# A change to a kernel

A Trainium2 kernel in raw Bass. Each change is traced through the code before it is run; then its result is given, and at the end why.

## The inputs

From the reference program:

~~~python
kernel_name = 'mk_xattn_ffn_d2_seqx_r8_7acc7f'
~~~

The reference program's inputs, by name, type and shape:

~~~text
x: float32 [8, 256, 128]
ctx_1024: float32 [8, 256, 128]
mask_Bx16xS2_ik1: int32 [8, 16, 256]
L0_xattn_Wq: float32 [128, 128]
L0_xattn_bq: float32 [128]
L0_xattn_Wk: float32 [128, 128]
L0_xattn_bk: float32 [128]
L0_xattn_Wv: float32 [128, 128]
L0_xattn_bv: float32 [128]
L0_ffn_W_router: float32 [128, 8]
L0_ffn_b_router: float32 [8]
L0_ffn_W1: float32 [8, 128, 512]
L0_ffn_b1: float32 [8, 512]
L0_ffn_W2: float32 [8, 512, 128]
L0_ffn_b2: float32 [8, 128]
L1_xattn_w_q: float32 [1024, 128]
L1_xattn_w_k: float32 [1024, 128]
L1_xattn_w_v: float32 [1024, 128]
L1_xattn_w_o: float32 [128, 1024]
L1_ffn_W_gate: float32 [128, 8]
L1_ffn_Wg: float32 [8, 128, 352]
L1_ffn_Wu: float32 [8, 128, 352]
L1_ffn_Wd: float32 [8, 352, 128]
~~~

## The kernel

This version passes the check below. Parts that the changes do not touch are left out, as marked.

~~~python
from contextlib import ExitStack
import numpy as np
import concourse.bass as bass
import concourse.mybir as mybir
from concourse.alu_op_type import AluOpType as ALU
F32, F32R, BF16 = mybir.dt.float32, mybir.dt.float32r, mybir.dt.bfloat16
I32, U32 = mybir.dt.int32, mybir.dt.uint32
ACT = mybir.ActivationFunctionType
AX = mybir.AxisListType.X
P = 128
B, S, D, H = 8, 256, 128, 16
QT = S // P
T = B * S
TT = T // P
# ... lines 15 to 19 left out
E, TOPK = 8, 2
# ... lines 21 to 77 left out
def program(nc, a, out):
    xs = [nc.dram_tensor(f"dispatch{n}", (ROWS, PAY), F32, kind="Internal").ap() for n in range(2)]
    yc = [nc.dram_tensor(f"results{n}", (TOPK * T, D), F32, kind="Internal").ap() for n in range(2)]
    with ExitStack() as ctx:
        def sb(name, shape, dt=F32):
            return ctx.enter_context(nc.sbuf_tensor(name, shape, dt))
        ps = ctx.enter_context(nc.psum_tensor("ps", [P, 8, 512], F32))
# ... lines 85 to 89 left out
        wr = sb("wr", [P, 2, E])
# ... lines 91 to 97 left out
        ct = sb("ct", [P, 2, S])
        work = sb("work", [P, 17408])
        pay = sb("pay", [P, 2, QT, TOPK, PAY])
        xnt = sb("xnt", [P, S])
# ... lines 102 to 111 left out
        top = sb("top", [P, TT, 8])
        topi = sb("topi", [P, QT, 8], U32)
        hot = sb("hot", [P, QT, TOPK, E], BF16)
        hots = sb("hots", [P, QT, E], BF16)
        seen = sb("seen", [P, 2, E], BF16)
# ... lines 117 to 120 left out
        hp = sb("hp", [P, QT, TOPK, E])
        sloti = sb("sloti", [P, 2, QT, TOPK], U32)
# ... lines 123 to 128 left out
        before = sb("before", [1, NTILE])
# ... lines 130 to 143 left out
        def cstb(name):
            return cb[:, slice(*_b[name])]
# ... lines 146 to 164 left out
        pt0 = work[:, 2048:6144].rearrange("p (h n) -> p h n", h=8)
        ot0 = work[:, 6144:8192].rearrange("p (r g n) -> p r g n", r=2, g=G)
        w1p = ra[:, :].rearrange("p (w l n) -> p w l n", w=3, l=2)
        qt1 = work[:, 0:4096].rearrange("p (r m n) -> p r m n", r=2, m=M1)
        kt1 = work[:, 4096:8192].rearrange("p (r m n) -> p r m n", r=2, m=M1)
        v1 = work[:, 8192:12288].rearrange("p (r t n) -> p r t n", r=2, t=QT)
        p1 = work[:, 12288:13824].rearrange("p (r h n) -> p r h n", r=2, h=2)
        pt1 = work[:, 13824:15360].rearrange("p (r h n) -> p r h n", r=2, h=2)
        ot1 = work[:, 15360:17408].rearrange("p (m n) -> p m n", m=M1)
# ... lines 174 to 181 stand in the diff
            st_in0 st_in1 wqk_in wqk_hi he_pad wqk_split wup_split st_split w2_in wd_in
            cb_ready mask_clear mask_ones mask_ready half_set v0_clear v0_ready bias_chain bias_ready blank_set blank_ready slots_blank0 slots_blank1
            qk_chi v_evac a_psum a_max mt_psum qm_ready b_psum b_exp ot_psum o_rec o_mul mx_clear seen_set
            s_psum s_max s_nb s_exp s_rec s_norm pt_psum pt_evac v1_evac op_psum wl_hi wl_split up_in0 up_in1 up_hi up_lo fin_in0 fin_in1 fin_in2 fin_in3 fin_one fin_sum out_done
            passed_sp passed_ve passed_po ln0_stats rs0_ready ve_chain rs0_var""".split()
        twice = dict(ctx_in0=64, ctx_in1=64, ctx_hi=B, ctx_split=B, ln_stats0=0, ln_stats1=4 * B, rs_chain0=0, rs_chain1=B, rs_ready0=0, rs_ready1=B, xn_ready=B, xt_psum=B, x_hi=B, x_split=B,
                     qk_psum=4 * B, qk_ready=4 * B, v_psum=B, pv_psum=4 * B, pv_evac=2 * B, x_add=B,
                     pay_ready=B, pay_dest=2 * B, pay_copy=B, t2_psum=B, t2_evac=B, lg_psum=B, top_done=2 * B, idx_done=2 * B,
                     hot_done=B, hots_done=B, seen_done=2 * (B - 1), diff_done=1, exp_done=1, wts_den=1, wts_one=1, wts_done=1, pfx_psum=B,
                     hp_done=B, slot_ready=B, sent0=256, sent1=256, table=17, table_ready=1, ends_ready=1,
# ... lines 192 to 196 left out
        def after(l, name, count):
            return s[name], count + l * twice[name]
# ... lines 199 to 201 left out
        def no(b):
            return 2 * b[0] + b[1]
        def par(b):
            return b[1] % 2
        def half(b):
            return b[0] + b[1] // 2
        def off(b, d):
            return (b[0], b[1] + d)
# ... lines 210 to 213 left out
        def pipeline(prologue, body, epilogue):
            prologue()
            for k in range(B):
                body((0, k), k < B - 1, k > 0)
            epilogue((0, B - 1))
        def pieces(b):
            q0 = {0: 0, 5: 4, 6: 8, 7: 12}.get(no(b)) if isinstance(b[0], int) else None
            return [] if q0 is None else list(range(q0, q0 + 4))
        def piece_parts(q):
# ... lines 223 to 228 stand in the diff
        def batches(body):
            for k in range(-1, B + 1):
                body((0, k))
# ... lines 232 to 236 left out
        def _(sp):
            sp.dma_start(x_sb[:, 0:4, :], a["x"][0:4 * P, :].rearrange("(t p) d -> p t d", p=P)).then_inc(s["xa_in"], 16)
            sp.dma_start(cf[:, :], a["cf"]).then_inc(s["consts_in"], 16)
            sp.dma_start(brow, a["brow"].to_broadcast([3, NB])).then_inc(s["bias_in"], 16)
            sp.dma_start(ct[:, 0, :], a["ctxT"][:, 0:S]).then_inc(s["ctx_in0"], 16)
            sp.dma_start(cbi[:, :], a["cb"]).then_inc(s["cb_ready"], 16)
            sp.dma_start(wv0[:, :], a["wv0"]).then_inc(s["wv_in"], 16)
            sp.dma_start(ct[:, 1, :], a["ctxT"][:, S:2 * S]).then_inc(s["ctx_in1"], 16)
            sp.dma_start(x_sb[:, 4:TT, :], a["x"][4 * P:T, :].rearrange("(t p) d -> p t d", p=P)).then_inc(s["xb_in"], 16)
            sp.dma_start(wr[:, 0, :], a["wr0"]).then_inc(s["wr_in"], 16)
            sp.dma_start(wr[:, 1, :], a["wr1"]).then_inc(s["wr_in"], 16)
            sp.dma_start(b1t[:, :, :], a["b1t"]).then_inc(s["b1_in"], 16)
            sp.dma_start(b2_bc[:, :], a["b2"].to_broadcast([P, E * D])).then_inc(s["b2_in"], 16)
            sp.dma_start(wo1[:, :, :], a["wo1"]).then_inc(s["wo_in"], 16)
            sp.wait_ge(s["blank_ready"], 1)
            for l in range(2):
                sp.dma_start(xs[l][ROWS - P:ROWS, :], blank[:, :]).then_inc(s[f"slots_blank{l}"], 16)
            sp.dma_start(w_dn[:, :], a["w2"]).then_inc(s["w2_in"], 16)
            def context(l, c):
                sp.wait_ge(*after(l, "v_psum", (no(c) - 1) * (4 if l else 1)))
                sp.wait_ge(*after(l, "ctx_split", no(c) - 1))
                sp.dma_start(ct[:, par(c), :], a["ctxT"][:, no(c) * S:(no(c) + 1) * S]).then_inc(s[f"ctx_in{par(c)}"], 16)
            for k in range(2, B):
                context(0, (0, k))
            def tiles(l):
                sp.wait_ge(*after(l, "ends_ready", 1))
                for e in range(E):
                    row = sp.value_load(ends_i[0:1, l, e:e + 1], min_val=e * REGION, max_val=e * REGION + T)
                    sp.dma_start(xs[l][bass.ds(row, P), :], blank[:, :]).then_inc(s[f"slots_blank{l}"], 16)
                sp.wait_ge(s[f"slots_blank{l}"], 16 * (1 + E))
                sp.wait_ge(*after(l, "table_ready", 1))
                sp.wait_ge(*after(l, "sent0", 16 * QT * TOPK * B // 2))
                sp.wait_ge(*after(l, "sent1", 16 * QT * TOPK * B // 2))
                for t in range(NTILE):
                    k = t % 4
                    if t >= 4:
                        sp.wait_ge(*after(l, "e_x", t - 3))
                        sp.wait_ge(*after(l, "e_dst", t - 3))
                    row = sp.value_load(tile_row[0:1, l, t:t + 1], min_val=0, max_val=ROWS - P)
                    sp.dma_start(xt[:, k, :], xs[l][bass.ds(row, P), :]).then_inc(s[f"xe_in{k}"], 16)
            def results(l, c):
                for ch in range(TOPK):
                    src = yc[l][ch * T + no(c) * S:ch * T + (no(c) + 1) * S, :].rearrange("(t p) d -> p t d", p=P)
                    sp.dma_start(ybuf[:, par(c), ch, :, :], src).then_inc(s[f"y_in{par(c)}"], 16)
# ... lines 281 to 291 stand in the diff
                results(0, (0, k))
                context(1, (0, k))
            tiles(1)
            all_out(1)
            for q in range(4):
                for ch in range(TOPK):
                    src = yc[1][ch * T + q * T // 4:ch * T + (q + 1) * T // 4, :].rearrange("(t p) d -> p t d", p=P)
                    sp.dma_start(yfin[:, ch, q * TT // 4:(q + 1) * TT // 4, :], src).then_inc(s[f"fin_in{q}"], 16)
        @block.tensor
        def _(pe):
            m = ps[:, 7, :]
            def transpose_x(l, c, free):
                if free:
                    pe.wait_ge(*free)
                pe.wait_ge(*after(l, "xn_ready", no(c) + 1))
                for t in range(QT):
                    tr = pe.transpose(m[:, t * P:(t + 1) * P], xn[:, par(c), t, :], ident)
                tr.then_inc(s["xt_psum"], 1)
            def project0(c, u):
                w, gp = 1 - u % 2, u // 2
                if u == 0:
                    pe.wait_ge(*after(0, "x_split", no(c) + 1))
                    pe.wait_ge(*after(0, "ctx_split", no(c) + 1))
# ... lines 315 to 322 left out
                for gi in range(2):
# ... lines 324 to 327 left out
                    mm = pe.matmul(o, sel[:, g * P:(g + 1) * P], maskb[:, no(c), :], start=False, stop=True)
                mm.then_inc(s["qk_psum"], 1)
            def values0(c):
                pe.wait_ge(*after(0, "qk_ready", 4 * no(c) + 3))
                for t in range(QT):
                    o = ps[:, 4, t * P:(t + 1) * P]
                    pe.matmul(o, ct[:, par(c), t * P:(t + 1) * P], wv0[:, :], start=True, stop=False)
                    mm = pe.matmul(o, cstb("ones"), cstb("bv"), start=False, stop=True)
                mm.then_inc(s["v_psum"], 1)
# ... lines 337 to 366 left out
            def mix0(b, g):
# ... lines 368 to 374 left out
                for t in range(QT):
                    for j in range(HB):
                        h = HB * g + j
                        mm = pe.matmul(ps[32 * j:32 * j + 32, 6, (g % 2) * S:(g % 2 + 1) * S], v0[:, par(b), t, h, :],
                                       pt0[:, h % 8, t * S:(t + 1) * S], start=(t == 0), stop=(t == QT - 1),
                                       skip_group_check=True)
                mm.then_inc(s["pv_psum"], 1)
# ... lines 382 to 387 left out
            def transpose_t2(l, b, free):
                if free:
                    pe.wait_ge(*free)
                pe.wait_ge(*after(l, "pay_ready", no(b) + 1))
                for t in range(QT):
                    tr = pe.transpose(m[:, t * P:(t + 1) * P], pay[:, par(b), t, 0, 0:D], ident)
                tr.then_inc(s["t2_psum"], 1)
            def logits(l, b, free):
                if free:
# ... lines 397 to 406 stand in the diff
                    pe.wait_ge(*free)
                pe.wait_ge(*after(l, "hots_done", no(b) + 1))
                if l == 0 and no(b) == 0:
                    pe.wait_ge(s["seen_set"], 1)
# ... lines 411 to 422 stand in the diff
                mm.then_inc(s["pfx_psum"], 1)
            pe.wait_ge(s["consts_in"], 16)
            def body0(b):
                c, c2, d = off(b, 1), off(b, 2), off(b, -1)
                for n in range(H):
                    scores0(b, c, n)
                    if n == 0 and ahead(b, 0):
                        need(pe, *after(0, "hp_done", no(b) - 1))
# ... lines 431 to 435 left out
                    if n == 2 and ahead(b, -1):
                        if ahead(b, 0):
                            pe.wait_ge(s["qm_ready"], 2 * no(b) + 2)
                        else:
                            pe.wait_ge(*after(0, "hp_done", no(d)))
# ... lines 441 to 448 left out
                    if n == 9 and ahead(b, 1):
                        if ahead(b, 2):
                            pe.wait_ge(*after(0, "x_split", no(c2) + 1))
# ... lines 452 to 475 left out
            def experts(l):
# ... lines 477 to 479 left out
                pe.wait_ge(*after(l, "hp_done", B))
# ... lines 481 to 484 left out
                for t in range(NTILE + 3):
# ... lines 486 to 494 left out
                    if 0 <= u < NTILE:
# ... lines 496 to 498 left out
                        for half_ in range(2 if l else 1):
                            bank = 1 + 2 * (u % 2) + half_ if l else 1 + u % 2
                            for n, (i, j) in enumerate(((0, 0), (1, 0), (0, 1))):
                                w = w_up[:, bass.ds(e[u] * (ff * (4 if l else 2)) + (2 * half_ + j) * ff, ff)]
                                mm = pe.matmul(ps[:, bank, 0:ff], ex[:, u % 2, i, :], w, start=(n == 0), stop=(n == 2))
                        mm.then_inc(s["e_h"], 1)
# ... lines 505 to 516 left out
                    if u >= 0:
# ... lines 518 to 522 left out
                        for k in range(cc):
                            mm = pe.matmul(ps[:, 7, 0:D], ht[:, u % 2, k * P:(k + 1) * P],
                                           w_dn[:, bass.ds(e[u] * (cc * D) + k * D, D)], start=(k == 0), stop=(k == cc - 1))
# ... lines 526 to 536 stand in the diff
                                       hl[:, par(c), w, j, :], start=(n == 0), stop=(n == 2))
                mm.then_inc(s["qk_psum"], 1)
            def project1_after(c, u, free):
                if free:
                    pe.wait_ge(*free)
# ... lines 542 to 548 stand in the diff
                mm.then_inc(s["v_psum"], 1)
            def scores1(b, pp, first):
                if pp == 0:
                    pe.wait_ge(*after(1, "qk_ready", 8 * no(b) + 8))
                if not (first and pp < 2):
                    pe.wait_ge(s["s_exp"], 8 * no(b) + pp - 1)
                banks = [ps[:, 2 * (pp % 2) + e, :] for e in range(2)]
                head = [slice(64 * e, 64 * e + 64) for e in range(2)]
                for e in range(2):
                    pe.matmul(banks[e][:, 0:3 * P].rearrange("p (c n) -> p c n", c=3)[:, 0:3:2, :], cstb("ident"),
                              cstb("causal").rearrange("p (c n) -> p c n", c=2), start=True, stop=True,
                              skip_group_check=True)
# ... lines 561 to 567 left out
            def turn1(b, pp, first):
                n = 8 * no(b) + pp
                pe.wait_ge(s["s_norm"], n + 1)
                if not (first and pp == 0):
                    pe.wait_ge(s["pt_evac"], n)
                for e in range(2):
                    for k in range(3):
                        tr = pe.transpose(ps[:, 4 + e, k * P:(k + 1) * P], p1[:, pp % 2, e, k * P:(k + 1) * P], ident)
                tr.then_inc(s["pt_psum"], 1)
            def mix1(b, pp, first):
# ... lines 578 to 587 left out
                for e in range(2):
                    mm = pe.matmul(ps[64 * e:64 * e + 64, 6, c0 + P:c0 + S],
                                   v1[:, par(b), 1, (2 * pp + e) * DK1:(2 * pp + e + 1) * DK1],
                                   pt1[:, pp % 2, e, S:3 * P], start=False, stop=True, skip_group_check=True)
                mm.then_inc(s["pv_psum"], 1)
            def output1(b, free):
                pe.wait_ge(*free)
                pe.wait_ge(*after(1, "pv_evac", 4 * no(b) + 4))
                for t in range(QT):
                    for k in range(M1):
                        mm = pe.matmul(m[:, t * P:(t + 1) * P], ot1[:, k, t * P:(t + 1) * P], wo1[:, k, :],
                                       start=(k == 0), stop=(k == M1 - 1))
                mm.then_inc(s["op_psum"], 1)
# ... lines 601 to 603 left out
            def qk(c, u):
                return after(1, "qk_ready", 8 * no(c) + u)
            def vv(c, n):
# ... lines 607 to 617 stand in the diff
                c, d, d2 = off(b, 1), off(b, -1), off(b, -2)
# ... lines 619 to 652 stand in the diff
                            project1_after(c, 7, qk(c, 7))
# ... lines 654 to 674 stand in the diff
        def _(act):
            act.dma_start(stage[:, 0, :], a["wqk"]).then_inc(s["wqk_in"], 16)
            act.dma_start(maskraw, a["mask"]).then_inc(s["mask_in"], 16)
            m = ps[:, 7, :]
            def x_high(l, c):
                act.wait_ge(*after(l, "xt_psum", no(c) + 1))
                act.activation(hl[:, par(c), 0, 0, :], m[:, 0:S], ACT.Copy).then_inc(s["x_hi"], 1)
# ... lines 682 to 687 left out
            def values_out0(c):
                act.wait_ge(*after(0, "v_psum", no(c) + 1))
# ... lines 690 to 702 left out
            def t2_out(l, b):
                act.wait_ge(*after(l, "t2_psum", no(b) + 1))
                act.activation(xnt[:, :], m[:, 0:S], ACT.Copy).then_inc(s["t2_evac"], 1)
# ... lines 706 to 773 left out
            for w in range(3):
                act.wait_ge(s[f"st_in{w % 2}"], 16 * (E // 2 + 1 + w // 2))
                act.activation(w1p[:, w, 0, :], stage[:, w % 2, :], ACT.Copy).then_inc(s["wl_hi"], 1)
# ... lines 777 to 783 stand in the diff
                act.wait_ge(*after(1, "v_psum", 4 * no(c) + n + 1))
                act.activation(v1[:, par(c), t, hf * 512:(hf + 1) * 512], ps[:, bank, :], ACT.Copy).then_inc(s["v1_evac"], 1)
            def load_piece(q):
# ... lines 787 to 791 left out
            def exps1(b, pp, first):
                n = 8 * no(b) + pp
                act.wait_ge(s["s_nb"], n + 1)
                if not (first and pp < 2):
                    act.wait_ge(s["pt_psum"], n - 1)
                    act.wait_ge(s["s_rec"], n - 1)
                for e in range(2):
                    bk = ps[:, 2 * (pp % 2) + e, :]
                    for t, cols in ((0, slice(0, P)), (1, slice(P, 3 * P))):
                        ac = act.activation(p1[:, pp % 2, e, cols], bk[:, cols], ACT.Exp, scale=SC1,
                                            bias=nb1[:, pp % 2, e, t:t + 1], accum_out=rs1[:, pp % 2, e, t:t + 1])
                ac.then_inc(s["s_exp"], 1)
            def take_out1(b, k, first=False):
                act.wait_ge(*after(1, "pv_psum", 8 * no(b) + 2 * k + 2))
                if k == 0 and not first:
                    act.wait_ge(s["op_psum"], no(b))
                act.activation(ot1[:, 2 * k:2 * k + 2, :], ps[:, 6, :].rearrange("p (k n) -> p k n", k=2),
# ... lines 809 to 841 stand in the diff
                        act.wait_ge(s[f"up_in{q % 2}"], 16 * (q // 2 + 1))
                        st, hi, _ = piece_parts(q)
                        act.activation(hi, st, ACT.Copy).then_inc(s["up_hi"], 1)
            def epilogue1(b):
                take_out1(b, 2)
                take_out1(b, 3)
                t2_out(1, b)
# ... lines 849 to 851 left out
            for q in range(4):
                act.wait_ge(s["fin_sum"], q + 1)
                dst = out[q * T // 4:(q + 1) * T // 4, :].rearrange("(t p) d -> p t d", p=P)
                act.dma_start(dst, x_sb[:, q * TT // 4:(q + 1) * TT // 4, :]).then_inc(s["out_done"], 16)
            act.wait_ge(s["out_done"], 64)
        @block.vector
        def _(ve):
# ... lines 859 to 890 left out
            def norm_out(l, b):
                if no(b) >= 2:
                    ve.wait_ge(*after(l, f"sent{par(b)}", 16 * QT * TOPK * half(b)))
                normalise(l, b, 1, lambda t: pay[:, par(b), t, 0, 0:D], "pay_ready", after(l, "rs_ready1", no(b) + 1))
            def x_low(l, c):
                ve.wait_ge(*after(l, "x_hi", no(c) + 1))
                ve.tensor_tensor(hl[:, par(c), 0, 1, :], m[:, 0:S], hl[:, par(c), 0, 0, :], ALU.subtract).then_inc(s["x_split"], 1)
            def qk0(c, u):
                w, gp = 1 - u % 2, u // 2
                ve.wait_ge(s["qk_chi"], 4 * no(c) + u + 1)
                dst = (kb if w else qb)[:, par(c), 2 * gp:2 * gp + 2, :].rearrange("p g n -> p (g n)")
                ve.tensor_tensor(dst, ps[:, BANK0[u], :], chib[:, :, :].rearrange("p g n -> p (g n)"),
                                 ALU.subtract).then_inc(s["qk_ready"], 1)
            def row_max(c, n):
# ... lines 905 to 908 left out
                ve.tensor_reduce(mx0[:, g // 2, :, 32 * j + 26 + g], ps[:, n % 2, :].rearrange("p (t n) -> p t n", t=QT), AX, ALU.max).then_inc(s["a_max"], 1)
            def place_max(c, gp):
                ve.wait_ge(s["mt_psum"], 2 * no(c) + gp + 1)
                q = qb[:, par(c), 2 * gp:2 * gp + 2, :]
                ve.scalar_tensor_tensor(out=q, in0=m[:, None, 0:S].broadcast_to([P, 2, S]), scalar=-1.0, in1=q,
                                        op0=ALU.mult, op1=ALU.add).then_inc(s["qm_ready"], 1)
            def attend0(b, parts=(0, 1, 2)):
# ... lines 916 to 920 left out
                if 1 in parts:
                    ve.wait_ge(s["o_rec"], n)
                    ve.tensor_tensor(att0[:, :, :, :], o[:, :, :, 0:DK0], rec0[:, :, :, None].broadcast_to([P, QT, H, DK0]),
                                     ALU.mult).then_inc(s["o_mul"], 1)
                if 2 in parts:
                    ve.wait_ge(s["o_mul"], n)
                    x2 = x_sb[:, QT * no(b):QT * no(b) + QT, :].rearrange("p t d -> p (t d)")
                    ve.tensor_tensor(x2, x2, att0[:, :, :, :].rearrange("p t h n -> p (t h n)"), ALU.add).then_inc(s["x_add"], 1)
            def choose(l, b, parts=range(4)):
                n = no(b)
# ... lines 931 to 941 stand in the diff
                                     cst("choice")[:, None, :].broadcast_to([P, QT * TOPK, E]),
                                     topi[:, :, 0:TOPK, None].broadcast_to([P, QT, TOPK, E]),
                                     ALU.is_equal).then_inc(s["hot_done"], 1)
                if 3 in parts:
                    ve.wait_ge(*after(l, "hot_done", n + 1))
                    need(ve, *after(l, "seen_done", 2 * n))
                    ve.tensor_tensor(hots[:, :, :], hot[:, :, 0, :], hot[:, :, 1, :], ALU.add).then_inc(s["hots_done"], 1)
            def weight_gap(l):
                ve.wait_ge(*after(l, "top_done", 2 * B))
                ve.tensor_tensor(dlt[:, :], top[:, :, 1], top[:, :, 0], ALU.subtract).then_inc(s["diff_done"], 1)
            def weigh(l):
                w = wts[:, l, :, :]
                ve.wait_ge(*after(l, "exp_done", 1))
                ve.tensor_scalar(den[:, :], edl[:, :], 1.0, None, ALU.add).then_inc(s["wts_den"], 1)
                ve.wait_ge(*after(l, "wts_den", 1))
                ve.reciprocal(w[:, :, 0], den[:, :]).then_inc(s["wts_one"], 1)
# ... lines 958 to 972 stand in the diff
                    nonlocal k
                    k += 1
# ... lines 975 to 981 stand in the diff
                                      cst("lots")[one, None, :].broadcast_to([1, E, T // P]), ALU.is_gt))
                link(ve.tensor_reduce(ntl[:, :], lots[:, :, :], AX, ALU.add))
                link(ve.tensor_tensor_scan(ends[:, :], cst("one8")[one, :], ntl[:, :], 0.0, ALU.mult, ALU.add))
                link(ve.tensor_tensor(past[:, :, :], cst("tile")[one, :, None].broadcast_to([1, NTILE, E]),
                                      ends[:, None, :].broadcast_to([1, NTILE, E]), ALU.is_ge))
                link(ve.tensor_reduce(which[:, :], past[:, :, :], AX, ALU.add))
                link(ve.tensor_tensor(pastn[:, :, :], past[:, :, :], ntl[:, None, :].broadcast_to([1, NTILE, E]), ALU.mult))
                link(ve.tensor_reduce(before[:, :], pastn[:, :, :], AX, ALU.add))
# ... lines 990 to 1004 left out
            def split_bias(cols):
# ... lines 1006 to 1009 left out
                ve.scalar_tensor_tensor(out=o, in0=h, scalar=cst("part2")[split3, :], in1=x, op0=ALU.mult,
                                        op1=ALU.add).then_inc(s["bias_ready"], 1)
            def body0(b):
                c, c2, d = off(b, 1), off(b, 2), off(b, -1)
                has, has2, behind = ahead(b, 1), ahead(b, 2), ahead(b, -1)
                for n in range(H):
# ... lines 1016 to 1023 left out
                    if behind:
# ... lines 1025 to 1027 left out
                        if n == 4:
                            attend0(d, (2,))
                            ve.wait_ge(*after(0, "x_add", no(d) + 1))
# ... lines 1031 to 1081 left out
            def experts(l):
# ... lines 1083 to 1088 left out
                for t in range(NTILE + 3):
# ... lines 1090 to 1117 left out
                    if u >= 0:
# ... lines 1119 to 1124 left out
                        else:
                            ve.tensor_copy(ye[:, u % 4, :], ps[:, 7, 0:D]).then_inc(s["e_yev"], 1)
# ... lines 1127 to 1145 left out
            def row_max1(b, pp, first):
# ... lines 1147 to 1149 left out
                ve.tensor_reduce(mx1[:, r, :, :], ps[:, 2 * r:2 * r + 2, 0:3 * P].rearrange("p h (c n) -> p h c n", c=3),
                                 AX, ALU.max).then_inc(s["s_max"], 1)
# ... lines 1152 to 1154 left out
                if not (first and pp < 2):
                    ve.wait_ge(s["s_exp"], n - 1)
                ve.tensor_scalar(nb1[:, r, :, :], mx1[:, r, :, 0:2], -SC1, None, ALU.mult).then_inc(s["s_nb"], 1)
            def recip1(b, pp, first):
                n = 8 * no(b) + pp
                r = pp % 2
                ve.wait_ge(s["s_exp"], n + 1)
# ... lines 1162 to 1170 left out
            def attend1(b):
                ve.wait_ge(s["op_psum"], no(b) + 1)
                for t in range(QT):
                    ve.tensor_tensor(tokens(b, t), tokens(b, t), m[:, t * P:(t + 1) * P], ALU.add).then_inc(s["x_add"], 1)
                ve.wait_ge(*after(1, "x_add", 2 * no(b) + 2))
            def body1(b, ahead, behind, more=True):
                first = no(b) == 0
# ... lines 1178 to 1193 stand in the diff
                        recip1(d, 7, False)
                    if p == 4 and behind:
                        stats(1, d, 1)
                    if p >= 2:
                        pt_out(b, p - 2, first)
                    elif behind:
# ... lines 1200 to 1214 stand in the diff
                attend1(b)
                stats(1, b, 1)
                norm_out(1, b)
                choose(1, b)
                place(1, b)
# ... lines 1220 to 1231 left out
            for q in range(4):
                ve.wait_ge(s[f"fin_in{q}"], 16 * TOPK)
# ... lines 1234 to 1242 left out
        def _(po):
# ... lines 1244 to 1249 left out
            po.memset(work[:, 13312:14336], 0.0).then_inc(s["mask_clear"], 1)
            po.sem_inc(s["blank_ready"], 1)
            def context_split(l, c):
                po.wait_ge(*after(l, f"ctx_in{par(c)}", 16 * (half(c) + 1)))
                po.tensor_copy(hl[:, par(c), 1, 0, :], ct[:, par(c), :]).then_inc(s["ctx_hi"], 1)
                po.wait_ge(*after(l, "ctx_hi", no(c) + 1))
                po.tensor_tensor(hl[:, par(c), 1, 1, :], ct[:, par(c), :], hl[:, par(c), 1, 0, :], ALU.subtract).then_inc(s["ctx_split"], 1)
            def inverse_root(l, c, z):
                at = slice(QT * no(c), QT * no(c) + QT)
                v, y, ch = var[:, z, at], rstd[:, z, at], f"rs_chain{z}"
                po.wait_ge(*after(l, f"ln_stats{z}", 4 * no(c) + 4))
                po.tensor_scalar(v, mv[:, z, at, 1], EPS, None, ALU.add).then_inc(s[ch], 1)
                po.wait_ge(*after(l, ch, no(c) + 1))
                po.tensor_tensor(y, v, minus_half[:, 0:QT], ALU.pow).then_inc(s[f"rs_ready{z}"], 1)
# ... lines 1264 to 1327 left out
            def send_one(l, b, t, ch):
                if t == 0 and ch == 0:
                    po.wait_ge(*after(l, "pay_dest", 2 * no(b) + 2))
                    po.wait_ge(*after(l, "pay_copy", no(b) + 1))
                    po.wait_ge(*after(l, "slot_ready", no(b) + 1))
# ... lines 1333 to 1368 left out
            def experts(l):
                for t in range(NTILE + 3):
                    u = t - 3
                    if u >= 0:
# ... lines 1373 to 1375 left out
                        po.indirect_dma_start(yc[l], bass.IndirectOffsetOnAxis(ap=dsti[:, k:k + 1], axis=0), ye[:, k, :], None,
                                              bounds_check=TOPK * T - 1, oob_is_err=False).then_inc(s[f"es_out{k}"], 16)
                    if t < NTILE:
                        k = t % 4
                        po.wait_ge(*after(l, f"xe_in{k}", 16 * (t // 4 + 1)))
# ... lines 1381 to 1388 stand in the diff
                po.wait_ge(s["s_rec"], n + 1)
                po.tensor_tensor(p1[:, r, :, 0:P], p1[:, r, :, 0:P], rc1[:, r, :, 0:1].broadcast_to([P, 2, P]), ALU.mult)
                po.tensor_tensor(p1[:, r, :, P:3 * P], p1[:, r, :, P:3 * P], rc1[:, r, :, 1:2].broadcast_to([P, 2, 2 * P]),
                                 ALU.mult).then_inc(s["s_norm"], 1)
# ... lines 1393 to 1398 stand in the diff
                            count_seen(1, d2)
                        if pp in (1, 2, 3, 4):
# ... lines 1401 to 1415 stand in the diff
            po.wait_ge(s["seen_set"], 2)
            po.wait_ge(s["slots_blank1"], 16)
            for k in range(B):
                body1((0, k), k < B - 2, k > 0)
            count_seen(1, (0, 6))
            send(1, (0, 6))
            inverse_root(1, (0, 7), 1)
# ... lines 1423 to 1475 left out
~~~

## The check

Each version is built for the chip and then run in the instruction-level simulator with its race detector on. The run must end, and the outputs must be finite and agree with the reference within bounds. A version can fail by a data race, a semaphore race, a deadlock, NaN or inf, wrong values, a read of memory that it has not written, or a refusal by the build. The simulator fills memory that was never written with NaN and refuses most reads of bytes that still belong to an earlier tile. The race detector takes semaphore waits and drains, with what follows from them, as order. Queue order serves between TensorE's matmuls and transposes, except in the row-tile case below; on another engine it does not order a compute instruction's write after an earlier compute instruction's read, whatever the distance. It also counts as data races, when nothing orders them, two engines on one PSUM bank and 32-partition quadrant, reads included; two matmuls from different row tiles of one tiling mode into one bank and quadrant; and two Pool instructions in which different Q7 cores both read or both write the same 16 partitions, the cores being counted from each operand's start partition. A wait on an engine's compute instruction covers its earlier compute instructions. Most reads of SBUF or PSUM bytes last written under another tensor's name are refused, padding included.

## Change 1, to the kernel above

~~~diff
--- before.py
+++ after.py
@@ -174,8 +174,7 @@
         xt = work[:, 0:4 * PAY].rearrange("p (r n) -> p r n", r=4)
         he = work[:, 1024:2048].rearrange("p (r n) -> p r n", r=2)
         ht = work[:, 2048:3072].rearrange("p (r n) -> p r n", r=2)
-        hb = work[:, 3072:4096].rearrange("p (r n) -> p r n", r=2)
-        ye = work[:, 4096:4096 + 4 * D].rearrange("p (r n) -> p r n", r=4)
+        ye = work[:, 3072:3072 + 4 * D].rearrange("p (r n) -> p r n", r=4)
         sg = work[:, 5120:5120 + 2 * F1].rearrange("p (r n) -> p r n", r=2)
         yfin = work[:, 8192:12288].rearrange("p (c t d) -> p c t d", c=TOPK, t=TT)
         once = """consts_in bias_in xa_in xb_in wv_in wr_in wo_in b1_in b2_in mask_in
@@ -223,6 +222,10 @@
             return stage[:, q % 2, 0:F1], w_up[:, 2 * q * F1:(2 * q + 1) * F1], w_up[:, (2 * q + 1) * F1:(2 * q + 2) * F1]
         def ahead(b, d):
             return not isinstance(b[0], int) or 0 <= no(b) + d < B
+        def lg_at(l):
+            return ps[:, 2, 3 * P:3 * P + QT * E] if l else ps[:, 7, 0:QT * E]
+        def pfx_at(l):
+            return ps[:, 0, 3 * P:3 * P + (QT + 1) * E] if l else ps[:, 7, S:S + (QT + 1) * E]
         def need(eng, sem, count):
             if count > 0:
                 eng.wait_ge(sem, count)
@@ -281,11 +284,14 @@
             def all_out(l):
                 for k in range(4):
                     sp.wait_ge(*after(l, f"es_out{k}", 16 * len(range(k, NTILE, 4))))
+            sp.wait_ge(s["v_psum"], B)
+            sp.wait_ge(s["ctx_split"], B)
+            for k in range(2):
+                sp.dma_start(ct[:, k, :], a["ctxT"][:, k * S:(k + 1) * S]).then_inc(s[f"ctx_in{k}"], 16)
             tiles(0)
             all_out(0)
             for k in range(2):
                 results(0, (0, k))
-                sp.dma_start(ct[:, k, :], a["ctxT"][:, k * S:(k + 1) * S]).then_inc(s[f"ctx_in{k}"], 16)
             sp.dma_start(w_dn[:, 0:E * C1 * D], a["wd"]).then_inc(s["wd_in"], 16)
             for k in range(2, B):
                 sp.wait_ge(*after(0, "comb", k - 1))
@@ -397,10 +403,10 @@
                     pe.wait_ge(*free)
                 pe.wait_ge(*after(l, "t2_evac", no(b) + 1))
                 for t in range(QT):
-                    o = m[:, t * E:(t + 1) * E]
-                    mm = pe.matmul(o, xnt[:, t * P:(t + 1) * P], wr[:, l, :], start=True, stop=bool(l))
+                    o = lg_at(l)[:, t * E:(t + 1) * E]
+                    mm = pe.matmul(o, xnt[:, t * P:(t + 1) * P], wr[:, l, :], start=True, stop=bool(l), skip_group_check=True)
                     if l == 0:
-                        mm = pe.matmul(o, cstb("ones"), cstb("br"), start=False, stop=True)
+                        mm = pe.matmul(o, cstb("ones"), cstb("br"), start=False, stop=True, skip_group_check=True)
                 mm.then_inc(s["lg_psum"], 1)
             def prefix(l, b, free):
                 if free:
@@ -411,12 +417,13 @@
                 pe.wait_ge(*after(l, "seen_done", 2 * no(b)))
                 tri, ones = cstb("tri"), cstb("ones")
                 last = no(b) == B - 1
-                pe.matmul(m[:, S:S + QT * E], ones, seen[:, par(b), None, :].broadcast_to([P, QT, E]), start=True, stop=False,
+                at = pfx_at(l)
+                pe.matmul(at[:, 0:QT * E], ones, seen[:, par(b), None, :].broadcast_to([P, QT, E]), start=True, stop=False,
                           skip_group_check=True)
-                pe.matmul(m[:, S:S + QT * E], tri, hots[:, :, :], start=False, stop=True, skip_group_check=True)
-                mm = pe.matmul(m[:, S + E:S + QT * E], ones, hots[:, 0, :], start=False, stop=True, skip_group_check=True)
+                pe.matmul(at[:, 0:QT * E], tri, hots[:, :, :], start=False, stop=True, skip_group_check=True)
+                mm = pe.matmul(at[:, E:QT * E], ones, hots[:, 0, :], start=False, stop=True, skip_group_check=True)
                 if last:
-                    o = m[:, S + QT * E:S + (QT + 1) * E]
+                    o = at[:, QT * E:(QT + 1) * E]
                     pe.matmul(o, ones, seen[:, par(b), :], start=False, stop=False, skip_group_check=True)
                     for t in range(QT):
                         mm = pe.matmul(o, ones, hots[:, t, :], start=False, stop=(t == QT - 1), skip_group_check=True)
@@ -526,11 +533,11 @@
                         mm.then_inc(s["e_y"], 1)
             experts(0)
             def project1(c, u, bank=7):
-                w, mm_ = u // 4, 2 * (u % 4)
+                w, mm_ = 1 - u // 4, 2 * (u % 4)
                 if u == 0:
+                    pe.wait_ge(*after(1, "ctx_split", no(c) + 1))
+                if u == 4:
                     pe.wait_ge(*after(1, "x_split", no(c) + 1))
-                if u == 4:
-                    pe.wait_ge(*after(1, "ctx_split", no(c) + 1))
                 for k in range(2):
                     for n, (i, j) in enumerate(((0, 0), (1, 0), (0, 1))):
                         mm = pe.matmul(ps[:, bank, k * S:(k + 1) * S], w1p[:, w, i, (mm_ + k) * P:(mm_ + k + 1) * P],
@@ -542,7 +549,8 @@
                 project1(c, u)
             def values1(c, n, free, bank=7):
                 t, hf = divmod(n, 2)
-                pe.wait_ge(*free)
+                if free:
+                    pe.wait_ge(*free)
                 for k, (i, j) in enumerate(((0, 0), (1, 0), (0, 1))):
                     mm = pe.matmul(ps[:, bank, :], hl[:, par(c), 1, i, t * P:(t + 1) * P], w1p[:, 2, j, hf * 512:(hf + 1) * 512],
                                    start=(k == 0), stop=(k == 2))
@@ -607,11 +615,15 @@
                 return (s["v1_evac"], 4 * no(c) + n)
             def prologue1():
                 c = (0, 0)
+                for u in range(4):
+                    project1(c, u, u)
+                for n in range(3):
+                    values1(c, n, None, 4 + n)
+                values1(c, 3, qk(c, 1), 0)
                 transpose_x(1, c, None)
-                for u in range(8):
-                    project1(c, u, u)
-                for n in range(4):
-                    values1(c, n, qk(c, 5 + n), 4 + n)
+                for u in range(4, 8):
+                    pe.wait_ge(*(qk(c, u - 2) if u < 7 else vv(c, 1)))
+                    project1(c, u, u - 3)
                 pe.wait_ge(*vv(c, 4))
             def body1(b, ahead, behind):
                 first = no(b) == 0
@@ -619,34 +631,33 @@
                 for p in range(M1):
                     scores1(b, p, first)
                     if p == 0 and no(b) >= 2:
-                        prefix(1, d2, after(1, "idx_done", 2 * no(d2) + 2))
-                    if ahead:
-                        if p == 0:
-                            pe.wait_ge(*vv(c, 0))
-                            transpose_x(1, c, None)
-                        elif p < 4:
-                            project1_after(c, 2 * p - 1, qk(c, 2 * p - 1))
-                        elif p == 4:
-                            project1_after(c, 6, after(1, "x_add", 2 * no(d) + 2) if behind else qk(c, 6))
-                        elif p == 5:
-                            values1(c, 0, qk(c, 8))
-                        elif p == 6:
-                            values1(c, 2, vv(c, 2))
+                        prefix(1, d2, None)
                     if p == 7 and behind:
-                        transpose_t2(1, d, vv(c, 4) if ahead else None)
-                    if p >= 2:
-                        turn1(b, p - 2, first)
-                    elif behind:
-                        turn1(d, 6 + p, False)
+                        logits(1, d, None)
                     if p >= 3:
                         mix1(b, p - 3, first)
                     elif behind:
                         mix1(d, 5 + p, False)
                     if ahead:
                         if p == 0:
-                            if no(b) >= 2:
-                                pe.wait_ge(*after(1, "hp_done", no(d2) + 1))
-                            project1(c, 0)
+                            transpose_x(1, c, vv(b, 4))
+                        elif p in (1, 2, 3):
+                            project1_after(c, 2 * p - 1, qk(c, 2 * p - 1))
+                        elif p == 4:
+                            project1_after(c, 6, after(1, "x_add", 2 * no(d) + 2) if behind else qk(c, 6))
+                        elif p == 5:
+                            values1(c, 0, qk(c, 8))
+                        elif p == 7:
+                            values1(c, 3, vv(c, 3))
+                    if p == 6 and behind:
+                        transpose_t2(1, d, vv(c, 2) if ahead else None)
+                    if p >= 2:
+                        turn1(b, p - 2, first)
+                    elif behind:
+                        turn1(d, 6 + p, False)
+                    if ahead:
+                        if p == 0:
+                            project1_after(c, 0, after(1, "x_split", no(c) + 1))
                         elif p in (1, 2):
                             project1_after(c, 2 * p, qk(c, 2 * p))
                         elif p == 4:
@@ -654,21 +665,21 @@
                         elif p == 5:
                             values1(c, 1, vv(c, 1))
                         elif p == 6:
-                            values1(c, 3, vv(c, 3))
+                            values1(c, 2, after(1, "t2_evac", no(d) + 1) if behind else vv(c, 2))
                     if p == 3 and behind:
-                        output1(d, qk(c, 6) if ahead else after(1, "hp_done", no(d2) + 1))
-                    if p == 7 and behind:
-                        logits(1, d, None)
+                        output1(d, qk(c, 6) if ahead else vv(b, 4))
             def epilogue1(b):
+                d = off(b, -1)
                 mix1(b, 5, False)
-                prefix(1, off(b, -1), after(1, "idx_done", 2 * no(b)))
+                pe.wait_ge(s["s_exp"], 8 * no(b) + 7)
+                prefix(1, d, None)
                 for pp in (6, 7):
                     turn1(b, pp, False)
                     mix1(b, pp, False)
-                output1(b, after(1, "hp_done", no(b)))
+                output1(b, after(1, "t2_evac", no(d) + 1))
                 transpose_t2(1, b, None)
                 logits(1, b, None)
-                prefix(1, b, after(1, "idx_done", 2 * no(b) + 2))
+                prefix(1, b, after(1, "hp_done", no(b)))
             pipeline(prologue1, body1, epilogue1)
             experts(1)
         @block.scalar
@@ -777,7 +788,7 @@
             experts(0)
             def qk_out(c, u, bank=7):
                 act.wait_ge(*after(1, "qk_psum", 8 * no(c) + u + 1))
-                dst = (kt1 if u // 4 else qt1)[:, par(c), 2 * (u % 4):2 * (u % 4) + 2, :]
+                dst = (qt1 if u // 4 else kt1)[:, par(c), 2 * (u % 4):2 * (u % 4) + 2, :]
                 act.activation(dst, ps[:, bank, :].rearrange("p (k n) -> p k n", k=2), ACT.Copy).then_inc(s["qk_ready"], 1)
             def v_out(c, n, bank=7):
                 t, hf = divmod(n, 2)
@@ -809,33 +820,42 @@
                                ACT.Copy).then_inc(s["pv_evac"], 1)
             def prologue1():
                 c = (0, 0)
-                x_high(1, c)
-                for u in range(8):
+                for u in range(4):
                     qk_out(c, u, u)
                 for n in range(4):
-                    v_out(c, n, 4 + n)
+                    v_out(c, n, 4 + n if n < 3 else 0)
+                x_high(1, c)
+                for u in range(4, 8):
+                    qk_out(c, u, u - 3)
             def body1(b, ahead, behind):
-                first = no(b) == 0 if isinstance(b[0], int) else False
+                first = no(b) == 0
                 c, d = off(b, 1), off(b, -1)
                 for p in range(M1):
-                    if ahead:
-                        if p == 0:
-                            x_high(1, c)
-                        elif p in (1, 2, 3, 4):
-                            qk_out(c, {1: 1, 2: 3, 3: 5, 4: 6}[p])
-                        elif p in (5, 6):
-                            v_out(c, 2 * p - 10)
-                    if p == 7 and behind:
-                        t2_out(1, d)
-                    exps1(b, p, first)
                     if p in (0, 2) and behind:
                         take_out1(d, 2 + p // 2)
                     if p in (4, 6):
                         take_out1(b, p // 2 - 2, first)
-                    if ahead and p in (0, 1, 2, 4):
-                        qk_out(c, {0: 0, 1: 2, 2: 4, 4: 7}[p])
-                    if p in (5, 6) and ahead:
-                        v_out(c, 2 * p - 9)
+                    if ahead:
+                        if p == 0:
+                            x_high(1, c)
+                        elif p in (1, 2, 3):
+                            qk_out(c, 2 * p - 1)
+                        elif p == 4:
+                            qk_out(c, 6)
+                        elif p == 5:
+                            v_out(c, 0)
+                        elif p == 7:
+                            v_out(c, 3)
+                    if p == 6 and behind:
+                        t2_out(1, d)
+                    exps1(b, p, first)
+                    if ahead:
+                        if p in (0, 1, 2):
+                            qk_out(c, 2 * p)
+                        elif p == 4:
+                            qk_out(c, 7)
+                        elif p in (5, 6):
+                            v_out(c, p - 4)
                     for q in pieces(b)[p:p + 1]:
                         if q + 1 < 2 * E:
                             load_piece(q + 1)
@@ -931,11 +951,11 @@
                 if 0 in parts:
                     ve.wait_ge(*after(l, "lg_psum", n + 1))
                     for t in range(QT):
-                        ve.max(top[:, QT * n + t, :], m[:, t * E:(t + 1) * E]).then_inc(s["top_done"], 1)
+                        ve.max(top[:, QT * n + t, :], lg_at(l)[:, t * E:(t + 1) * E]).then_inc(s["top_done"], 1)
                 if 1 in parts:
                     ve.wait_ge(*after(l, "top_done", 2 * n + 2))
                     for t in range(QT):
-                        ve.max_index(topi[:, t, :], top[:, QT * n + t, :], m[:, t * E:(t + 1) * E]).then_inc(s["idx_done"], 1)
+                        ve.max_index(topi[:, t, :], top[:, QT * n + t, :], lg_at(l)[:, t * E:(t + 1) * E]).then_inc(s["idx_done"], 1)
                 if 2 in parts:
                     ve.wait_ge(*after(l, "idx_done", 2 * n + 2))
                     ve.tensor_tensor(hot[:, :, :, :].rearrange("p t c e -> p (t c) e"),
@@ -958,15 +978,17 @@
                 ve.wait_ge(*after(l, "wts_one", 1))
                 ve.tensor_tensor(w[:, :, 1], edl[:, :], w[:, :, 0], ALU.mult).then_inc(s["wts_done"], 1)
                 ve.wait_ge(*after(l, "wts_done", 1))
-            def place(l, b):
+            def place(l, b, parts=(0, 1)):
                 n = no(b)
-                ve.wait_ge(*after(l, "pfx_psum", n + 1))
-                pos = m[:, S:S + QT * E].rearrange("p (t e) -> p t e", t=QT)
-                ve.tensor_tensor(hp[:, :, :, :], hot[:, :, :, :], pos[:, :, None, :].broadcast_to([P, QT, TOPK, E]),
-                                 ALU.mult).then_inc(s["hp_done"], 1)
-                ve.wait_ge(*after(l, "hp_done", n + 1))
-                with nc.allow_low_precision(reason="slots are whole numbers"):
-                    ve.tensor_reduce(sloti[:, par(b), :, :], hp[:, :, :, :], AX, ALU.add).then_inc(s["slot_ready"], 1)
+                if 0 in parts:
+                    ve.wait_ge(*after(l, "pfx_psum", n + 1))
+                    pos = pfx_at(l)[:, 0:QT * E].rearrange("p (t e) -> p t e", t=QT)
+                    ve.tensor_tensor(hp[:, :, :, :], hot[:, :, :, :], pos[:, :, None, :].broadcast_to([P, QT, TOPK, E]),
+                                     ALU.mult).then_inc(s["hp_done"], 1)
+                if 1 in parts:
+                    ve.wait_ge(*after(l, "hp_done", n + 1))
+                    with nc.allow_low_precision(reason="slots are whole numbers"):
+                        ve.tensor_reduce(sloti[:, par(b), :, :], hp[:, :, :, :], AX, ALU.add).then_inc(s["slot_ready"], 1)
             def table(l):
                 k = 0
                 def link(op):
@@ -975,7 +997,7 @@
                     op.then_inc(s["table"], 1)
                     ve.wait_ge(*after(l, "table", k))
                 one = slice(0, 1)
-                total = m[one, S + QT * E:S + (QT + 1) * E]
+                total = pfx_at(l)[one, QT * E:(QT + 1) * E]
                 ve.tensor_copy(ends_i[:, l, :], total).then_inc(s["ends_ready"], 1)
                 link(ve.tensor_tensor(cnt[:, :], total, cst("region")[one, :], ALU.subtract))
                 link(ve.tensor_tensor(lots[:, :, :], cnt[:, :, None].broadcast_to([1, E, T // P]),
@@ -1178,16 +1200,16 @@
                 c, d, d2 = off(b, 1), off(b, -1), off(b, -2)
                 for p in range(M1):
                     if p == 0 and no(b) >= 2:
-                        choose(1, d2)
+                        place(1, d2, (0,))
                     if p == 4 and behind:
                         attend1(d)
-                    if p == 6 and behind:
-                        norm_out(1, d)
+                    if p == 7 and behind:
+                        choose(1, d, (0, 1))
                     row_max1(b, p, first)
+                    if p == 0 and no(b) >= 2:
+                        place(1, d2, (1,))
                     if p == 0 and ahead:
                         x_low(1, c)
-                    if p == 0 and no(b) >= 2:
-                        place(1, d2)
                     if p >= 1:
                         recip1(b, p - 1, first)
                     elif behind:
@@ -1200,15 +1222,18 @@
                         pt_out(d, 6 + p, False)
                     if p == 1 and more:
                         enter1(off(b, 2))
-                    if p == 4 and more:
+                    if p == 5 and behind:
+                        norm_out(1, d)
+                    if p == 6 and more:
                         norm_in(1, off(b, 2))
+                    if p == 7 and behind:
+                        choose(1, d, (2, 3))
                     for q in pieces(b)[p:p + 1]:
                         ve.wait_ge(s["up_hi"], q + 1)
                         st, hi, lo = piece_parts(q)
                         ve.tensor_tensor(lo, st, hi, ALU.subtract).then_inc(s["up_lo"], 1)
             def epilogue1(b):
                 recip1(b, 7, False)
-                choose(1, off(b, -1))
                 place(1, off(b, -1))
                 pt_out(b, 6, False)
                 pt_out(b, 7, False)
@@ -1381,8 +1406,9 @@
                         if t >= 4:
                             po.wait_ge(*after(l, f"es_out{k}", 16 * (t // 4)))
                         po.tensor_copy(dsti[:, k:k + 1], xt[:, k, D:PAY].bitcast(U32)).then_inc(s["e_dst"], 1)
+            context_split(1, (0, 0))
+            context_split(1, (0, 1))
             experts(0)
-            context_split(1, (0, 0))
             def norm1(b, pp):
                 n = 8 * no(b) + pp
                 r = pp % 2
@@ -1393,6 +1419,8 @@
             def body1(b, more, behind):
                 d2 = off(b, -2)
                 for pp in range(M1):
+                    if pp == 4 and behind:
+                        inverse_root(1, off(b, -1), 1)
                     norm1(b, pp)
                     if no(b) >= 2:
                         if pp == 0:
@@ -1401,15 +1429,12 @@
                             send_one(1, d2, (pp - 1) // 2, (pp - 1) % 2)
                     if pp == 2 and more:
                         inverse_root(1, off(b, 2), 0)
-                    if pp == 4 and behind:
-                        inverse_root(1, off(b, -1), 1)
                     if pp == 5 and more:
                         po.wait_ge(*after(1, "v_psum", 4 * no(b) + 4))
                         context_split(1, off(b, 2))
                     if pp == 7 and behind:
                         pack(1, off(b, -1))
             inverse_root(1, (0, 0), 0)
-            context_split(1, (0, 1))
             inverse_root(1, (0, 1), 0)
             po.wait_ge(s["wl_split"], 3)
             po.tensor_scalar(seen[:, 0, :], cst("region"), 1.0 / P, None, ALU.mult).then_inc(s["seen_set"], 1)
~~~

### Trace

**Step 1, hunks in order.**
- Views: `hb` goes; `ye` moves from work 4096:4608 to 3072:3584.
- `lg_at`/`pfx_at`: layer 0 keeps bank 7; layer 1 puts logits in bank 2 columns 384:400 and prefix in bank 0 columns 384:408.
- SP: layer-1 loads of `ct` 0 and 1 move ahead of `tiles(0)`, behind `v_psum`, `ctx_split` ≥ 8.
- PE `logits`, `prefix`: use the new places.
- `project1`: K first (u 0–3), Q after; waits swapped.
- `values1`, `prologue1`, `body1`, `epilogue1` on PE: new order and banks.
- ACT: `qk_out` target swapped, prologue and body reordered.
- DVE: `choose`, `place`, `table` read the new places; `place` split; `choose(1, d)` moves to p=7.
- Pool: both first context splits precede `experts(0)`; `inverse_root(…,1)` moves before `norm1(b,4)`.

**Step 2, early context load.** Can the DMA overwrite `ct` in use? Slot 1 was last read by `values0(7)` and Pool's split of 7; `v_psum` ≥ 8 and `ctx_split` ≥ 8 cover both. Pool then waits `ctx_in0` ≥ 64+16 = 80, a count only the fifth load reaches. Later, `context(1,(0,2))` waits `v_psum` ≥ 8+4 and `ctx_split` ≥ 9, so block 0 is finished with slot 0.

The split writes `hl[:,par,1]`, which `project0(7)` read. `v_psum` alone might not cover its last u. But Pool's layer-0 sends must precede `experts(0)`, because SP's tile loads wait for `sent0/1`, and `send_one` for block 7 waits `slot_ready` 8, behind PE's prefix 7. Those reads are over.

**Step 3, prologue before layer 0's results are combined.** Inside `prologue1`, PE enters banks 0–3 with no explicit free wait. The last expert matmul reads `ht`, whose evacuation follows that tile's transpose and up-projection reads, so banks other than 7 are drained; the evacuation lines themselves are left out. Bank 7 is first touched by `transpose_x`, which waits `xn_ready`, downstream of `es_out` and hence of the `ye` copy.

Banks by hand: u 0–3 in 0–3, values 0–2 in 4–6, value 3 in bank 0 after `qk_ready` 1. Then u=4 in bank 1 after qk 2, u=5 in bank 2 after 3, u=6 in bank 3 after 4, u=7 in bank 4 after v evacuation 1. ACT's order is K 0–3, V 0–3 (bank 0 for n=3), `x_high`, Q 4–7 in banks 1–4. Counts and banks agree.

**Step 4, work overlay.** ACT now writes `kt1` slot 0, work 4096:6144, while `ye` may still be going out. The old `ye` lay there; the new one is 3072:3584, inside `qt1` slot 1 (2048:4096). That is first written in body 0 at p=2, after Q projection 4 waits `x_split` of block 1, downstream of `all_out(0)`. `ht` ends at 3072, so nothing overlaps `ye` during the experts. `v1` slot 0 (8192:10240) meets no printed expert view. Uses of `hb` would lie in lines left out; none is printed.

**Step 5, bank 0, prefix beside scores.** Middle trip b=3: `scores1(3,0)` waits `s_exp` ≥ 23, so exps(2,6) has left banks 0 and 1. `prefix(1,(0,1))` then writes bank 0 while `s_psum` may already be met. Does `row_max1(3,0)` collide? DVE first runs `place(1,d2,(0,))`, which waits `pfx_psum`; only then does it read scores. ACT reads after `s_nb`, later still. The next PE write to bank 0, `scores1(3,2)`, waits `s_exp` 25, behind both readers.

Does `start=True` harm the scores? The Trainium skill's PSUM page says first_mm clears bits over the bank, not data, and the score groups are complete. The total column uses `start=False` on bits just cleared, so it overwrites, then adds.

**Step 6, bank 2, logits.** At p=7 `scores1(b,7)` fills banks 2 and 3; `logits(1,d)` follows. DVE runs `choose(1,d,(0,1))`, waiting `lg_psum` and reading twice, before `row_max1(b,7)`; ACT again waits `s_nb`. `scores1(b+1,1)` waits exps(b,7), behind all of it. No two engines meet in bank 2.

**Step 7, bank 7 through a body.** `transpose_x(c)` waits `vv(b,4)`; u=0 waits `x_split`, behind ACT's and DVE's reads; u=1..5 each wait the previous evacuation; `output1(d)` waits qk 6; u=6 waits `x_add`; u=7 qk 7; value 0 waits qk 8, value 1 `vv` 1, `transpose_t2` `vv` 2, value 2 `t2_evac`, value 3 `vv` 3. For b=0 the chain skips t2. For b=7 `output1` waits `vv(7,4)`, and `transpose_t2` waits `pay_ready`, behind `attend1`. Every user is paired with the reader before it.

**Step 8, cycles among queues.** At p=0 ACT does `take_out1(d,2)` (needs mix 5, issued before `transpose_x`), `x_high`, then exps(b,0), which needs turn (d,6); that needs norm (d,6), from a recip in the previous body. At p=4 `attend1(d)` needs `output1` from p=3, which needs `qk_out` 5 and `take_out1(d,3)` from p=2 and p=3. Pool's `inverse_root` waits `stats` in DVE's p=4, before recip(b,4) at p=5; `norm_out` at p=5 follows that recip. At p=6 ACT does `take_out1(b,1)` (mix 3 precedes t2 on PE), `t2_out`, then exps(b,6), needing turn (b,4), which follows t2. At p=7 value 3 needs `v_out` 2, from p=6. No loop forms.

**Step 9, routing buffers and tail.** `choose(1,d)` at b needs `seen_done` 14+2(b−1); Pool's `count_seen(b−2)` ran after `norm1(b,0)`. `hots` is rewritten after `pfx_psum(b−2)` was waited in `place`; `hot` after `hp_done`. Blocks chosen: 0–6 in bodies 1–7, 7 in the epilogue. Placed: 0–5, then 6 and 7.

In the epilogue PE waits `s_exp` 63, so exps(7,6) has left bank 0; the last prefix waits `hp_done` for block 6; logits 7 come after turn (7,7), behind exps(7,7). `output1` waits t2 of block 6. `table(1)` reads bank 0 before `table_ready`, and no expert tile is loaded before that.

**Step 10, K and Q swap.** w=1 pairs `hl` context with `w1p[:,1]`, and `qk_out` sends u<4 to `kt1`. u=0 waits `ctx_split`, u=4 `x_split`. Values follow K and are unchanged.

**Step 11, weighing.** No fault was found. The riskiest new access is the layer-1 prefix into bank 0 beside fresh scores; `place(1, d2, (0,))` ahead of `row_max1` closes it. Residual doubt lies in the unprinted expert evacuations and scratch. The forecast is a pass.

Verdict before the run: it passes the check (chance of passing: 85 in 100).

### Result

The version passed the check. It also gave the right result on a Trainium2 chip.

## Why change 1 passed

A near version failed with a data race:

~~~text
RaceCondition: Single-core race (core 0)
WRITE(work) without proper synchronization with prior op READ(work) that updates es_out0 to 160, but this WRITE only waited on es_out0 >= 144. The prior op is SDMA packets on SWDGE queue 0 (qPoolDynamic) engines 0,1,2,3,4,5,6,7,8,9,10,11,12,13,14,15 (#79 on engine 0).
Prior Instruction I-17927 :  PL DMACopy out=[dt.float32@results0_set:[[128, 4096], [1, 128]]] in=[dt.float32@work_set+4096:[[17408, 128], [1, 128]], dt.uint32@dsti_set:[[4, 128], [1, 1]], R[Pool_val_4095_17925]] queue=qPoolDynamic mode=Copy oob_is_err=False cce_op=AluOpType.bypass single_packet=False ant_dge_precooked=False  update:S[es_out0]+=16
[cut]
~~~

From that version to this one:

~~~diff
--- before.py
+++ after.py
@@ -175,6 +175,5 @@
         he = work[:, 1024:2048].rearrange("p (r n) -> p r n", r=2)
         ht = work[:, 2048:3072].rearrange("p (r n) -> p r n", r=2)
-        hb = work[:, 3072:4096].rearrange("p (r n) -> p r n", r=2)
-        ye = work[:, 4096:4096 + 4 * D].rearrange("p (r n) -> p r n", r=4)
+        ye = work[:, 3072:3072 + 4 * D].rearrange("p (r n) -> p r n", r=4)
         sg = work[:, 5120:5120 + 2 * F1].rearrange("p (r n) -> p r n", r=2)
         yfin = work[:, 8192:12288].rearrange("p (c t d) -> p c t d", c=TOPK, t=TT)
~~~

The weakest place is the new head start of layer 1. `prologue1` now begins with K projections 0–3, which inside `prologue1` wait for `ctx_split` alone, so ACT's `qk_out` can fill `kt1` slot 0 (work 4096:6144) before SP's `all_out(0)`. Change 1 therefore also moves `ye` to 3072:3584, inside `qt1` slot 1 (2048:4096). Those columns are first written by Q projection 6 of block 1, at p=4. Q waits for `x_split`, which comes after layer 0's results have been combined.

The near version differs only in keeping the `hb` view, which no other line of the diff touches, and in leaving `ye` at 4096:4608. The first K write covers 4096:4608, all four slots. Its message names a DMA reading 128 columns from `work_set+4096`, which is `ye` slot 0, with `es_out0` due at 160. The offending write had only 144 behind it: nine sends to slot 0, not the tenth. The writer is cut off; it is likely `qk_out(c, 0, 0)`.

The rule comes from the message and from the skill's DMA page: a DMA is over only at its full completion count. Before change 1, `ye` at 4096 was safe because the prologue started with `transpose_x` and the `x_split` wait, both later than `all_out(0)`. The near version was not run on a chip.

The trace in hindsight. The forecast was right. Step 4 decided it: it saw that K lands on the old `ye`, and that the new place is reused only behind `x_split`. Its p=2 is the first write to `qt1` slot 1; the `ye` columns themselves come at p=4.

One slip: step 8's "`qk_out` 5 and `take_out1(d,3)` from p=2 and p=3" reverses the places, p=3 and p=2 respectively. The conclusion stands.

Step 3 on drained expert banks, and step 4 on `hb` and the combining chain, rested on left-out lines. Step 4 also passed over `sg` at 5120, inside `kt1` slot 0. The pass settles these doubts for the simulator; the chip run gave right results.

To carry over. When a phase is started earlier, list every view of the shared scratch that its first writes cover, and check that outgoing DMAs still reading those bytes have reached their full semaphore count before the write.
